# A change to a kernel

A Trainium2 kernel in raw Bass. Each change is traced through the code before it is run; then its result is given, and at the end why.

## The inputs

From the reference program:

~~~python
kernel_name = 'mk_flamingo_gated_d2_seqx_r4_b9f3e1'
~~~

The reference program's inputs, by name, type and shape:

~~~text
x: float32 [32, 112, 256]
ctx_512: float32 [32, 375, 128]
g_xattn: float32 [2]
g_ffn: float32 [2]
L0_xattn_Wq: float32 [256, 256]
L0_xattn_bq: float32 [256]
L0_xattn_Wk: float32 [128, 256]
L0_xattn_bk: float32 [256]
L0_xattn_Wv: float32 [128, 256]
L0_xattn_bv: float32 [256]
L0_xattn_Wo: float32 [256, 256]
L0_xattn_bo: float32 [256]
L0_ffn_wf: float32 [256, 256]
L0_ffn_uf: float32 [256, 256]
L0_ffn_bf: float32 [256]
L0_ffn_wi: float32 [256, 256]
L0_ffn_ui: float32 [256, 256]
L0_ffn_bi: float32 [256]
L0_ffn_wc: float32 [256, 256]
L0_ffn_uc: float32 [256, 256]
L0_ffn_bc: float32 [256]
L0_ffn_wo: float32 [256, 256]
L0_ffn_uo: float32 [256, 256]
L0_ffn_bo: float32 [256]
L0_ffn_in_c: float32 [256]
L1_xattn_Wq: float32 [256, 1024]
L1_xattn_Wk: float32 [128, 1024]
L1_xattn_Wv: float32 [128, 1024]
L1_xattn_Wo: float32 [1024, 256]
L1_xattn_bo: float32 [256]
L1_ffn_centroids: float32 [64, 256]
L1_ffn_expert_biases: float32 [64]
L1_ffn_Ws_up: float32 [256, 128]
L1_ffn_Ws_down: float32 [128, 256]
L1_ffn_W_up: float32 [64, 256, 128]
L1_ffn_W_down: float32 [64, 128, 256]
~~~

## The kernel

This version passes the check below. Parts that the changes do not touch are left out, as marked.

~~~python
import math
from contextlib import ExitStack
import concourse.bass as bass
from concourse import mybir
from concourse.alu_op_type import AluOpType as ALU
F32 = mybir.dt.float32
U32 = mybir.dt.uint32
I32 = mybir.dt.int32
ACT = mybir.ActivationFunctionType
AX = mybir.AxisListType.X
P = 128
LN_EPS = 1e-5
TOP_K = 8
# ... lines 14 to 24 left out
ORDER_C = [
    (0, "pre", "ctxT", "dve"), (1, "post", "va3", "dve"), (1, "own", "v10", "act"), (1, "own", "v11", "dve"),
# ... lines 27 to 59 left out
class Lanes:
    def __init__(self, order, n_seq):
        self.order, self.n_seq = order, n_seq
        self.lane = {name: lane for _, _, name, lane in order}
        self.n = {(lane, k): sum(x[1] == k and x[3] == lane for x in order)
                  for lane in set(self.lane.values()) for k in ("pre", "post", "own")}
    def before(self, i, name):
# ... lines 67 to 69 left out
        if const and i < 0:
            base, has = 0, {"pre"}
        elif const and i == 0:
            base, has = pre, {"pre", "own"}
        elif const and i == self.n_seq:
            base, has = self.n_seq * (pre + own) + (i - 1) * post, {"post"}
        else:
            base = i * (pre + own + post) + (pre - post)
            has = {"own", "post"} | ({"pre"} if not (const and i == self.n_seq - 1) else set())
        k = 0
        for _, kind, x, of in self.order:
            if x == name:
                return base + k
            k += kind in has and of == lane
        raise KeyError(name)
    def out(self, j, name):
        if isinstance(j, int) and j < 0:
            return 0
        kind = next(k for _, k, x, _ in self.order if x == name)
        return self.before(j + {"pre": -1, "post": 1, "own": 0}[kind], name) + 1
    def run(self, hooks, i, h, par, first=False, last=False):
        for slot, kind, name, _ in self.order:
# ... lines 92 to 107 left out
def bcast(v, n, p=P):
    return v.rearrange("(o n) -> o n", o=1).to_broadcast([p, n])
def seq(a, j):
    return a[bass.ds(j, 1)].rearrange("o q d -> (o q) d")
def flat(a):
    return a.rearrange("p a b -> p (a b)")
def experts_shape(t):
    NB, NQ, _ = t["x"].shape
    E = t["L1_ffn_W_up"].shape[0]
    cap = -(-NB * NQ // P) * P + P
    tiles = (TOP_K * NB * NQ + (P - 1) * E) // P
    return cap, -(-tiles // 16) * 16
def allocate(nc, es, t):
    def sb(name, shape):
        return es.enter_context(nc.sbuf_tensor(name, shape, F32))
    NB, NQ, D = t["x"].shape
    H = 16
    INNER = t["L1_xattn_Wq"].shape[1]
    E = t["L1_ffn_W_up"].shape[0]
# ... lines 127 to 141 left out
        chosen=sb("chosen", [NQ, E]),
# ... lines 143 to 145 left out
def allocate_a(nc, es, t):
    def sb(name, shape):
        return es.enter_context(nc.sbuf_tensor(name, shape, F32))
    NB, NQ, D = t["x"].shape
# ... lines 150 to 161 left out
def setup(nc, t, w, bank):
    NB, NQ, D = t["x"].shape
    H, CC = 16, D // P
    DK0 = D // H
    E = t["L1_ffn_W_up"].shape[0]
    with ExitStack() as es:
        def sb(name, shape):
            return es.enter_context(nc.sbuf_tensor(name, shape, F32))
        def sem(name):
            return es.enter_context(nc.semaphore(name))
        cen, bo_raw, g_raw = sb("cen", [E, D]), sb("bo_raw", [P, 2, D]), sb("g_raw", [P, 4])
        CAP, _ = experts_shape(t)
        region_i = es.enter_context(nc.sbuf_tensor("region_i", [P, E], I32))
        more = sem("more_consts")
        in_c, nat = sb("in_c", [P, CC]), sb("nat", [P, len(GATE_WEIGHTS), CC, D])
        rows_i = es.enter_context(nc.sbuf_tensor("rows_i", [P, 3], I32))
# ... lines 178 to 199 left out
        with nc.Block() as block:
            @block.sync
            def _(sp):
# ... lines 203 to 208 left out
            def _(pool):
# ... lines 210 to 215 left out
                nc.gpsimd.iota(region_i[:], pattern=[[CAP // 8, 64]], base=0, channel_multiplier=0).then_inc(more, 1)
                pool.wait_ge(consts, 2)
                nc.gpsimd.affine_select(out=ident[:], in_=ident[:], compare_op=ALU.not_equal, fill=1.0, base=0,
                                        pattern=[[-1, P]], channel_multiplier=1).then_inc(consts, 1)
                nc.gpsimd.iota(rows_i[:, 0:1], pattern=[[0, 1]], base=0, channel_multiplier=1).then_inc(halved, 1)
                pool.wait_ge(more, 4)
                nc.gpsimd.affine_select(out=w["earlier"][:], in_=w["earlier"][:], compare_op=ALU.is_gt, fill=0.0, base=0,
                                        pattern=[[1, P]], channel_multiplier=-1).then_inc(more, 1)
            @block.scalar
            def _(act):
# ... lines 226 to 230 left out
            def _(pe):
# ... lines 232 to 254 left out
            def _(dve):
# ... lines 256 to 274 left out
                nc.vector.tensor_scalar(w["half"][:, 1:2], rows_i[:, 2:3], float(DK0) ** -0.5, None, ALU.mult).then_inc(halved, 1)
                dve.wait_ge(halved, 4)
                nc.vector.tensor_scalar(w["half"][:, 0:1], w["half"][:, 1:2], -1.0, float(DK0) ** -0.5, ALU.mult, ALU.add).then_inc(halved, 1)
# ... lines 278 to 286 left out
def layer0_phase(nc, t, w, bank, x1pre_d, rows_d):
    x, ctx = t["x"], t["ctx_512"]
    NB, NQ, D = x.shape
    NK = ctx.shape[1]
    H, CC = 16, D // P
# ... lines 292 to 297 left out
    uses = Lanes(ORDER_A, NB)
# ... lines 299 to 313 left out
        return 2 * NT * i + mine, 2 * NT * i + n - mine
    def place(name):
        return [x for _, _, x, _ in uses.order].index(name)
    def later(*names):
        return max(names, key=place)
    for one, other in (("ctxT", "k0"), ("ctxT", "k1"), ("ctxT", "v01"), ("ctxT", "v2"), ("xT", "q"), ("va1", "wo"), ("wo", "lnT"),
                       ("lnT", "gate_f"), ("lnT", "gate_i"), ("lnT", "gate_g"), ("lnT", "h_in")):
        assert place(one) < place(other)
    last_post = later("gate_f", "gate_i", "gate_g", "h_in")
    with ExitStack() as es:
        def sb(name, shape):
            return es.enter_context(nc.sbuf_tensor(f"{name}_0", shape, F32))
        def sem(name):
            return es.enter_context(nc.semaphore(f"{name}_0"))
        kT = [sb(f"kT{n}", [P, CC, NK]) for n in range(2)]
        qT = [sb(f"qT{n}", [P, CC, 2, NQ]) for n in range(2)]
        ctxn = [sb(f"ctxn{n}", [P, KC, P]) for n in range(2)]
        ctxT = sb("ctxT", [P, NK])
        vals = [sb(f"vals{n}", [P, KC, H, 32]) for n in range(2)]
        xt = [sb(f"xt{n}", [NQ, D]) for n in range(2)]
        xres = [sb(f"xres{n}", [NQ, D]) for n in range(2)]
        xln, x1ln = sb("xln", [NQ, D]), sb("x1ln", [NQ, D])
        xT, x1T = sb("xT", [P, CC, NQ]), sb("x1T", [P, CC, NQ])
        stage = sb("stage", [NQ, 2 * D])
        E = t["L1_ffn_W_up"].shape[0]
# ... lines 339 to 346 stand in the diff
        stats, spare = sb("stats", [NQ, 2, 16]), sb("spare", [NQ, 2])
        nmax, rsum, rinv = sb("nmax", [NQ, 4]), sb("rsum", [NQ, 2, H]), sb("rinv", [NQ, H])
        rexp, rT = sb("rexp", [NQ, NV, P]), sb("rT", [P, NV, NQ])
        gates, upd = sb("gates", [P, 3, CC, NQ]), sb("upd", [P, 3, CC * NQ])
        x_in, ctx_in = ([sem(f"{a}{n}") for n in range(2)] for a in ("x_in", "ctx_in"))
        stored, weights_in = sem("stored"), sem("weights_in")
        scored, maxed, exped = sem("scored"), sem("maxed"), sem("exped")
        turned, kept_dve, kept_act = sem("turned"), sem("kept_dve"), sem("kept_act")
        inverted, expanded = sem("inverted"), sem("expanded")
        lane_full, lane_free = ({lane: sem(f"{lane}_lane_{a}") for lane in lane_bank} for a in ("full", "free"))
        x_stats, x_rstd, x_normed, xres_ready = sem("x_stats"), sem("x_rstd"), sem("x_normed"), sem("xres_ready")
        y_stats, y_rstd, y_normed = sem("y_stats"), sem("y_rstd"), sem("y_normed")
        spare_set, updated, padded, cf_made = sem("spare_set"), sem("updated"), sem("padded"), sem("cf_made")
        def wait_kept(eng, i, n):
            by_dve, by_act = kept(i, n)
            wait(eng, kept_dve, by_dve)
            wait(eng, kept_act, by_act)
        def freed(eng, j, name):
            wait(eng, lane_free[uses.lane[name]], uses.out(j, name))
        with nc.Block() as block:
            @block.sync
            def _(sp):
                def load(j, par):
                    wait(sp, x_normed, j - 1)
                    wait(sp, xres_ready, j - 1)
# ... lines 372 to 374 left out
                    rows = ctx[bass.ds(j, 1)].rearrange("o k d -> (o k) d")
# ... lines 376 to 390 left out
                def clear(row):
                    sp.dma_start(rows_d[bass.ds(row, P), :], nowhere[:]).then_inc(cleared, 16)
                def body(i, par, first, last):
# ... lines 394 to 397 left out
                    if not isinstance(i, int):
                        clear(i * (2 * CAP))
                        clear(i * (2 * CAP) + CAP)
                sp.wait_ge(nowhere_made, 2)
                walk(nc.sync, NB, body)
                store(NB - 1)
                sp.wait_ge(cleared, 16 * (E - 8))
# ... lines 405 to 407 left out
            def _(pe):
# ... lines 409 to 428 left out
                def left(mm, name):
                    mm.then_inc(lane_full[uses.lane[name]], 1)
                def values(v):
                    def f(i, par, n):
# ... lines 433 to 435 left out
                        for g in (2 * v, 2 * v + 1):
                            for c, (_, size) in enumerate(KEYS):
# ... lines 438 to 512 left out
                hooks = {"xT": transposed("xT", xln, x_normed), "ctxT": ctx_transposed, "wo": wo, "lnT": transposed("lnT", x1ln, y_normed),
# ... lines 514 to 542 left out
                mm.then_inc(lane_full["act"], 1)
            def full(eng, lane, n):
                eng.wait_ge(lane_full[lane], n + 1)
                return lane_bank[lane]
            def room_in_pT(eng, i, n):
                wait(eng, lane_full["dve"], uses.out(i - 1, f"va{n // 8}"))
            @block.scalar
            def _(act):
# ... lines 551 to 622 left out
            def _(dve):
# ... lines 624 to 631 left out
                def inverse(i, par, v):
# ... lines 633 to 637 left out
                    nc.vector.tensor_copy(rexp[:, v, :].rearrange("q (h d) -> q h d", d=DK),
                                          rinv[:, heads].unsqueeze(2).to_broadcast([NQ, H // NV, DK])).then_inc(expanded, 1)
# ... lines 640 to 645 left out
                def moments(src, st, j, counted):
                    nc.vector.bn_stats(st[:, 0:6], src).then_inc(counted, 1)
                    wait_apart(dve, counted, 3 * j + 1, spare)
                    nc.vector.bn_aggr(st[:, 6:8], st[:, 0:6]).then_inc(counted, 1)
                    dve.wait_ge(counted, 3 * j + 2)
                    nc.vector.tensor_scalar(st[:, 8:9], st[:, 7:8], LN_EPS, None, ALU.add).then_inc(counted, 1)
# ... lines 652 to 662 left out
                def norm_y(p):
                    norm(stage[:, 0:D], x1ln, stats[:, 1, :], p, y_rstd, y_normed)
# ... lines 665 to 670 left out
                def keep_v(cs):
                    def f(j, par, n):
# ... lines 673 to 675 left out
                        wait(dve, lane_full["dve"], uses.out(j - 2, "va1"))
# ... lines 677 to 751 left out
                    body(i, i % 2, i == 0, i == NB - 1)
                update(NB - 2)
                for _, kind, name, _ in uses.order:
                    if kind == "post" and name in hooks:
                        hooks[name](NB - 1, 1, uses.before(NB, name))
                    if name == "wo":
                        moments_y(NB - 1)
                        norm_y(NB - 1)
                update(NB - 1)
                full(dve, "act", uses.out(NB - 1, last_post))
                nc.vector.tensor_tensor(w["cf"][:NQ, :], lane_bank["act"][:NQ, :D], w["bo_ffn"][:NQ, :], ALU.add).then_inc(cf_made, 1)
                dve.wait_ge(cf_made, 1)
            @block.gpsimd
            def _(pool):
                def power(st, j, counted, rstd):
                    pool.wait_ge(counted, 3 * j + 3)
                    nc.gpsimd.tensor_tensor(st[:, 9:10], st[:, 8:9], w["neg_half"][:NQ, :], ALU.pow).then_inc(rstd, 1)
                def before(j, par):
                    power(stats[:, 0, :], j, x_stats, x_rstd)
                    pool.wait_ge(x_in[par], loads(j, par))
                    freed(pool, j - 2, "wo")
                    nc.gpsimd.tensor_tensor(xres[par][:], xt[par][:], w["tgbo"][0][:NQ, :], ALU.add).then_inc(xres_ready, 1)
                for n in range(2):
                    nc.gpsimd.memset(vals[n][:], 0.0).then_inc(padded, 1)
                nc.gpsimd.memset(prob[:, :, NK:], 0.0).then_inc(padded, 1)
# ... lines 777 to 799 stand in the diff
    NK = ctx.shape[1]
    H, CC = 16, D // P
    DK = t["L1_xattn_Wq"].shape[1] // H
    PAIRS = H * DK // P
    KEYS = key_chunks(NK)
    KC = len(KEYS)
    E = t["L1_ffn_W_up"].shape[0]
    NT = H // 4
    HALF = H * DK // 2
    assert D == 2 * P and ctx.shape[2] == P and 4 * NQ <= 512 and DK == 64 and HALF == 512
    uses = Lanes(ORDER_C, NB)
    s_bank, pt_bank = bank[0:4], bank[4:6]
    lane_bank = {"dve": bank[6], "act": bank[7]}
    ident, g_tanh = w["ident"], w["g_tanh"]
    RING = 8
    PT_RING = 8
    DVE_KEEPS = ()
    N_ROUTER = 11
    N_PLACED = 5 + TOP_K
    def loads(j, par):
        return (j - par) * 8 + 16
    def kept_by_dve(n):
        return n % 4 in DVE_KEEPS
    def place(name):
        return [x for _, _, x, _ in uses.order].index(name)
    def later(*names):
        return max(names, key=place)
    for one, other in ([("ctxT", f"k{p}") for p in range(PAIRS)] + [("ctxT", f"v0{c}") for c in range(KC)]
                       + [("xT", "q0"), ("xT", "q1"), ("va3", "wo"), ("wo", "lnT"), ("lnT", "router"), ("lnT", "shared_up"),
# ... lines 829 to 834 left out
    with ExitStack() as es:
        def sb(name, shape):
            return es.enter_context(nc.sbuf_tensor(f"{name}_1", shape, F32))
        def sem(name):
            return es.enter_context(nc.semaphore(f"{name}_1"))
        in_wup = pieces(wup)
        kT0, qT0, ctxT0 = in_wup([P, PAIRS, NK]), in_wup([P, PAIRS, NQ]), in_wup([P, NK])
        assert PAIRS * (NK + NQ) < E // 4 * D < PAIRS * (NK + NQ) + NK
        kT1, qT1 = in_wup([P, PAIRS, NK]), in_wup([P, PAIRS, NQ])
        ctxT1, ctxn0, ctxn1 = in_wup([P, NK]), in_wup([P, KC, P]), in_wup([P, KC, P])
        h_in, h_out, xln = in_wup([NQ, D]), in_wup([NQ, D]), in_wup([NQ, D])
        kT, qT, ctxT, ctxn = (kT0, kT1), (qT0, qT1), (ctxT0, ctxT1), (ctxn0, ctxn1)
        prob = in_wup([NQ, RING, KC * P])
        vals = in_wup([P, KC, H * DK])
        assert 2 * PAIRS * (NK + NQ) + 2 * NK + 2 * KC * P + 3 * D + RING * KC * P > E // 4 * 3 * D
        xt = [sb(f"xt{n}", [NQ, 2 * D]) for n in range(2)]
        xres = [sb(f"xres{n}", [NQ, D]) for n in range(2)]
        x1ln = sb("x1ln", [NQ, D])
        xT, x1T = sb("xT", [P, CC, NQ]), sb("x1T", [P, CC, NQ])
        stage, x3 = sb("stage", [NQ, D]), sb("x3", [NQ, D])
        pT = sb("pT", [P, PT_RING, KC * NQ])
        oT = [sb(f"oT{n}", [P, PAIRS, NQ]) for n in range(2)]
        stats, spare = sb("stats", [NQ, 2, 16]), sb("spare", [NQ, 2])
        nmax, rsum, rinv = sb("nmax", [NQ, 4]), sb("rsum", [NQ, 2, H]), sb("rinv", [NQ, H])
        rexp, rT = sb("rexp", [NQ, 2, 4 * DK]), sb("rT", [P, 2, 2 * NQ])
        rt, rts = sb("rt", [NQ, 8, E]), sb("rts", [NQ, 16])
        z, sig, hs = sb("z", [P, NQ]), sb("sig", [P, 2, NQ]), sb("hs", [P, NQ])
        placing, w8 = sb("placing", [NQ, 2 + TOP_K, E]), sb("w8", [NQ, 2 * TOP_K])
        slot_w = sb("slot_w", [NQ, TOP_K])
# ... lines 864 to 869 stand in the diff
        CH = -(-N // P)
        N_TABLE, N_MADE = 14 + 3 * CH, 15 + 4 * CH
        tiles_i, tiles = in_wq([P, 2, E]).bitcast(I32), in_wq([P, E])
        upto, picked, ahead, more = (in_wq([P, E]) for _ in range(4))
        final = in_wq([P, E + 1])
        tau_i, tau = in_wq([P, CH]).bitcast(I32), in_wq([P, CH])
        found, tab = in_wq([P, 4, CH]), in_wq([P, CH, 2]).bitcast(I32)
        overlaps = flat(pT[:])[:, TOP_K * (D + 2):TOP_K * (D + 2) + CH * P]
        counted, made, tau_made, spread = sem("counted"), sem("made"), sem("tau_made"), sem("spread")
        tab_out, tab_in, wup_in = sem("tab_out"), sem("tab_in"), sem("wup_in")
        x_in, ctx_in = ([sem(f"{a}{n}") for n in range(2)] for a in ("x_in", "ctx_in"))
        x3_out = sem("x3_out")
        scored, maxed, exped = sem("scored"), sem("maxed"), sem("exped")
        turned, kept_dve, kept_act = sem("turned"), sem("kept_dve"), sem("kept_act")
        inverted, expanded = sem("inverted"), sem("expanded")
        lane_full, lane_free = ({lane: sem(f"{lane}_lane_{a}") for lane in lane_bank} for a in ("full", "free"))
        x_stats, x_rstd, x_normed, xres_ready = sem("x_stats"), sem("x_rstd"), sem("x_normed"), sem("xres_ready")
        y_stats, y_rstd, y_normed = sem("y_stats"), sem("y_rstd"), sem("y_normed")
        spare_set, prob_padded = sem("spare_set"), sem("prob_padded")
        h_in_ready, h_ready, x2_ready = sem("h_in_ready"), sem("h_ready"), sem("x2_ready")
        routed, sig_exp, kept_rows = sem("routed"), sem("sig_exp"), sem("kept_rows")
        placed, scattered, shared, shared_exp = sem("placed"), sem("scattered"), sem("shared"), sem("shared_exp")
        wdn_in, numbered, renumbered, weighted = sem("wdn_in"), sem("numbered"), sem("renumbered"), sem("weighted")
        def wait_kept(eng, i, n):
            by_dve, by_act = kept(i, n)
            wait(eng, kept_dve, by_dve)
            wait(eng, kept_act, by_act)
# ... lines 897 to 903 left out
        with nc.Block(no_gpsimd_drain=True) as block:
            @block.sync
            def _(sp):
                def load(j, par):
# ... lines 908 to 912 left out
                    rows = ctx[bass.ds(j, 1)].rearrange("o k d -> (o k) d")
# ... lines 914 to 940 left out
                sp.wait_ge(lane_full["dve"], uses.out(NB - 1, "va3"))
# ... lines 942 to 952 left out
            def _(pe):
# ... lines 954 to 974 left out
                def left(mm, name):
                    mm.then_inc(lane_full[uses.lane[name]], 1)
                def values(g):
                    def f(i, par, n):
# ... lines 979 to 981 left out
                        for a in range(2):
                            for c, (_, size) in enumerate(KEYS):
# ... lines 984 to 1066 left out
                hooks = {"xT": transposed("xT", xln, x_normed), "ctxT": ctx_transposed, "wo": wo, "lnT": transposed("lnT", x1ln, y_normed),
# ... lines 1068 to 1080 left out
                    for g in range(NT):
                        n = 4 * g
                        uses.run(hooks, i, n, par, first, last)
                        next_scores(i, par, g, last)
                        uses.run(hooks, i, n + 1, par, first, last)
                        turn(i, n)
                        turn(i, n + 1)
                        uses.run(hooks, i, n + 2, par, first, last)
                        turn(i, n + 2)
                        turn(i, n + 3)
                        uses.run(hooks, i, n + 3, par, first, last)
                for i in range(NB):
                    body(i, i % 2, i == 0, i == NB - 1)
                def count():
                    pe.wait_ge(exped, H * NB)
                    pe.matmul(bank[0][:, :E], w["ones"][:NQ, :], w["chosen"][:], start=True, stop=False)
                    pe.matmul(bank[0][:, :E], w["ones"][:NQ, :], rt[:, 4, :], start=False, stop=True).then_inc(counted, 1)
                rank_alone = hooks["rank"]
                def rank_and_count(p, par, n):
                    rank_alone(p, par, n)
                    count()
                hooks["rank"] = rank_and_count
                uses.run(hooks, NB, None, 0, last=True)
                for c in range(CH):
                    pe.wait_ge(made, N_MADE - CH + c + 1)
# ... lines 1106 to 1112 stand in the diff
                return lane_bank[lane]
            def valued(eng, i, g):
                wait(eng, lane_full["dve"], uses.out(i, f"va{g}"))
            def room_in_pT(eng, i, n):
                g = n // 4 - PT_RING // 4
                valued(eng, i if g >= 0 else i - 1, g % NT)
            def room_in_vals(eng, j, half):
                valued(eng, j - 1, 2 * half + 1)
            @block.scalar
            def _(act):
                def exponentials(i, par, n):
                    r = n % 4
                    act.wait_ge(maxed, H * i + n + 1)
                    if n == 0:
                        wait(act, inverted, NT * (i - 1))
                    wait(act, turned, H * i + n + 1 - RING)
                    nc.scalar.activation(prob[:, n % RING, :NK], s_bank[r][:NQ, :NK], ACT.Exp, bias=nmax[:, r:r + 1],
                                         accum_out=rsum[:, par, n:n + 1]).then_inc(exped, 1)
                def keep_turned(i, n):
                    act.wait_ge(turned, H * i + n + 1)
                    room_in_pT(act, i, n)
                    nc.scalar.copy(pT[:, n % PT_RING, :], pt_bank[n % 2][:, :KC * NQ]).then_inc(kept_act, 1)
                def q(g):
                    def f(j, par, n):
                        misc = full(act, "act", n)
                        wait(act, scored, H * (j - 1))
                        nc.scalar.activation(flat(qT[par][:, 4 * g:4 * g + 4, :]), misc[:, :4 * NQ], ACT.Copy,
                                             scale=float(DK) ** -0.5).then_inc(lane_free["act"], 1)
# ... lines 1141 to 1182 left out
                    elif not last:
                        exponentials(i + 1, 1 - par, n + 4 - H)
                def tanhs(i, n, last):
                    if n == 0 and not last:
                        tanh_h(i + 1)
                def body(i, par, first, last):
                    for g in range(NT):
                        n = 4 * g
                        tanhs(i, n, last)
                        uses.run(hooks, i, n, par, first, last)
                        next_exponentials(i, par, n, last)
                        tanhs(i, n + 1, last)
                        uses.run(hooks, i, n + 1, par, first, last)
                        keep_turned(i, n)
                        keep_turned(i, n + 1)
                        next_exponentials(i, par, n + 1, last)
                        tanhs(i, n + 2, last)
                        uses.run(hooks, i, n + 2, par, first, last)
                        next_exponentials(i, par, n + 2, last)
                        next_exponentials(i, par, n + 3, last)
                        tanhs(i, n + 3, last)
                        uses.run(hooks, i, n + 3, par, first, last)
                        keep_turned(i, n + 2)
                        keep_turned(i, n + 3)
# ... lines 1207 to 1212 stand in the diff
                    r = n % 4
                    dve.wait_ge(scored, H * i + n + 1)
                    nc.vector.tensor_reduce(nmax[:, r:r + 1], s_bank[r][:NQ, :NK], AX, ALU.max, negate=True).then_inc(maxed, 1)
                def keep_turned(i, n):
                    dve.wait_ge(turned, H * i + n + 1)
                    room_in_pT(dve, i, n)
                    nc.vector.tensor_copy(pT[:, n % PT_RING, :], pt_bank[n % 2][:, :KC * NQ]).then_inc(kept_dve, 1)
                def inverse(i, par, g):
                    heads = slice(4 * g, 4 * g + 4)
                    dve.wait_ge(exped, H * i + 4 * g + 4)
                    nc.vector.reciprocal(rinv[:, heads], rsum[:, par, heads]).then_inc(inverted, 1)
                    dve.wait_ge(inverted, NT * i + g + 1)
                    freed(dve, i if g >= 2 else i - 1, f"r{(g - 2) % NT}")
                    nc.vector.tensor_copy(rexp[:, g % 2, :].rearrange("q (h d) -> q h d", d=DK),
                                          rinv[:, heads].unsqueeze(2).to_broadcast([NQ, 4, DK])).then_inc(expanded, 1)
                def normalise(g):
                    def f(i, par, n):
                        misc = full(dve, "dve", n)
                        freed(dve, i, f"r{g}")
                        nc.vector.tensor_tensor(flat(oT[par][:, 2 * g:2 * g + 2, :]), misc[:, :2 * NQ], rT[:, g % 2, :],
                                                ALU.mult).then_inc(lane_free["dve"], 1)
                    return f
                def moments(src, st, j, counted):
                    nc.vector.bn_stats(st[:, 0:6], src).then_inc(counted, 1)
                    wait_apart(dve, counted, 3 * j + 1, spare)
                    nc.vector.bn_aggr(st[:, 6:8], st[:, 0:6]).then_inc(counted, 1)
                    dve.wait_ge(counted, 3 * j + 2)
                    nc.vector.tensor_scalar(st[:, 8:9], st[:, 7:8], LN_EPS, None, ALU.add).then_inc(counted, 1)
# ... lines 1241 to 1259 left out
                def norm_y(p):
                    wait(dve, kept_rows, p)
                    norm(stage[:], x1ln, stats[:, 1, :], p, y_rstd, y_normed)
# ... lines 1263 to 1306 left out
                def choose(p):
                    step = counter(routed, N_ROUTER, p, 2)
                    step(nc.vector.max(rts[:, 0:TOP_K], rt[:, 2, :]))
                    step(nc.vector.match_replace(rt[:, 3, :], rts[:, 0:TOP_K], rt[:, 2, :], GONE))
# ... lines 1311 to 1323 left out
                def place_in(p, par, n):
# ... lines 1325 to 1329 left out
                    step(nc.vector.max(w8[:, 0:TOP_K], placing[:, 1, :]), False)
                def pick(p, ks):
                    for k in ks:
                        nc.vector.scalar_tensor_tensor(out=placing[:, 2 + k, :], in0=placing[:, 1, :], scalar=w8[:, k:k + 1], in1=rt[:, 6, :],
                                                       op0=ALU.is_equal, op1=ALU.mult,
                                                       accum_out=w8[:, TOP_K + k:TOP_K + k + 1]).then_inc(placed, 1)
                def place_end(p):
                    nc.vector.tensor_tensor(w["chosen"][:], w["chosen"][:], rt[:, 4, :], ALU.add).then_inc(placed, 1)
                    if p < NB - 1:
                        wait(dve, scattered, 16 * TOP_K * p)
                    nc.vector.tensor_scalar(ids[:] if p < NB - 1 else ids_last, w8[:, 0:TOP_K], -1.0, None, ALU.add).then_inc(placed, 1)
                    dve.wait_ge(placed, N_PLACED * p + N_PLACED - 1)
                    nc.vector.tensor_scalar(slot_w[:] if p < NB - 1 else slot_w_last, w8[:, TOP_K:], g_tanh[:NQ, 3:4], None, ALU.mult).then_inc(placed, 1)
# ... lines 1343 to 1361 left out
                parts_y = [(2, moments_y), (4, norm_y), (9, choose), (11, sigmoids), (12, weigh), (9, shared_silu),
                           (15, lambda p: pick(p, range(0, 2))), (14, lambda p: pick(p, range(2, 6))),
                           (13, lambda p: pick(p, range(6, 8))), (15, place_end)]
# ... lines 1365 to 1374 left out
                for _, part in parts_x:
# ... lines 1376 to 1416 left out
                def tile_counts():
                    dve.wait_ge(counted, 1)
                    dve.wait_ge(tau_made, 1)
                    step(nc.vector.memset(final[:, E:], float(E * CAP)))
                    step(nc.vector.tensor_copy(tau, tau_i))
                    step(nc.vector.tensor_scalar(tiles_i[:, 0, :], bank[0][:, :E], float(P - 1), None, ALU.add))
                    step(nc.vector.tensor_scalar(final[:, :E], bank[0][:, :E], -float(P), 0.0, ALU.add, ALU.max))
                    step(nc.vector.scalar_tensor_tensor(out=final[:, :E], in0=final[:, :E], scalar=-1.0, in1=w["region"][:], op0=ALU.add, op1=ALU.add))
                def tile_table():
# ... lines 1426 to 1428 left out
                    step(nc.vector.tensor_scalar(ahead, tiles, -float(P), float(CAP), ALU.mult, ALU.add))
                    step(nc.vector.tensor_tensor(more, final[:, 1:], final[:, :E], ALU.subtract))
                    for c in range(CH):
                        for to, of in enumerate((w["ones"][:, :E], ahead, more)):
                            step(nc.vector.scalar_tensor_tensor(out=picked, in0=upto, scalar=tau[:, c:c + 1], in1=of,
                                                                op0=ALU.is_le, op1=ALU.mult, accum_out=found[:, to, c:c + 1]))
                    step(nc.vector.tensor_scalar(tab[:, :, 0], found[:, 0, :], float(E - 1), None, ALU.min))
                    step(nc.vector.scalar_tensor_tensor(out=found[:, 3, :], in0=tau, scalar=float(P), in1=found[:, 1, :], op0=ALU.mult, op1=ALU.add))
                    step(nc.vector.scalar_tensor_tensor(out=found[:, 2, :], in0=found[:, 2, :], scalar=final[:, 0:1], in1=found[:, 3, :],
                                                        op0=ALU.add, op1=ALU.min))
                    step(nc.vector.tensor_copy(tab[:, :, 1], found[:, 2, :]))
                    assert done[0] == N_TABLE
                def overlapped():
                    step(nc.vector.tensor_tensor(found[:, 3, :], found[:, 3, :], found[:, 2, :], ALU.subtract))
                    for c in range(CH):
                        step(nc.vector.tensor_scalar(overlaps[:, c * P:(c + 1) * P], ident[:], found[:, 3, c:c + 1], None, ALU.mult))
                    assert done[0] == N_MADE
                    dve.wait_ge(spread, 1)
                    nc.vector.tensor_scalar(beyond, bank[1][:, :CH * P], tau[:, 0:1], float(NOWHERE), ALU.is_gt, ALU.mult)
                done = [0]
                post("va3")
                post("wo")
                moments_y(p)
                norm_y(p)
                post("lnT")
                post("router")
                choose(p)
# ... lines 1456 to 1464 stand in the diff
                overlapped()
            @block.gpsimd
            def _(pool):
                def power(st, j, counted, rstd):
                    pool.wait_ge(counted, 3 * j + 3)
                    nc.gpsimd.tensor_tensor(st[:, 9:10], st[:, 8:9], w["neg_half"][:NQ, :], ALU.pow).then_inc(rstd, 1)
                def residual_x(j, par):
                    pool.wait_ge(x2_ready, j + 1)
# ... lines 1473 to 1478 stand in the diff
                    if not (isinstance(p, int) and p == 0):
                        nc.gpsimd.tensor_scalar(rows[:, :, D], rows[:, :, D], float(NQ * TOP_K), None, ALU.add).then_inc(renumbered, 1)
                def weighted_rows(p):
                    if not (isinstance(p, int) and p == 0):
                        pool.wait_ge(renumbered, p)
                    pool.wait_ge(kept_rows, p + 1)
                    pool.wait_ge(placed, N_PLACED * (p + 1))
                    nc.gpsimd.tensor_copy(rows[:, :, D + 1], slot_w[:]).then_inc(weighted, 1)
                    pool.wait_ge(weighted, p + 1)
                def scatter(ks):
                    for k in ks:
                        nc.gpsimd.indirect_dma_start(rows_d, bass.IndirectOffsetOnAxis(ap=ids[:, k:k + 1], axis=0),
                                                     rows[:, k, :], None).then_inc(scattered, 16)
                def before(j, par):
                    power(stats[:, 0, :], j, x_stats, x_rstd)
                    residual_x(j, par)
                def after(p):
                    power(stats[:, 1, :], p, y_stats, y_rstd)
                    if not (isinstance(p, int) and p == 0):
                        weighted_rows(p - 1)
                        scatter(range(TOP_K))
                    fill(p)
                nc.gpsimd.iota(numbers[:], pattern=[[1, TOP_K]], base=0, channel_multiplier=TOP_K).then_inc(numbered, 1)
                pool.wait_ge(numbered, 1)
# ... lines 1503 to 1508 stand in the diff
                    if not first:
                        after(i - 1)
                for i in range(NB):
                    body(i, i % 2, i == 0, i == NB - 1)
                p = NB - 1
                nc.gpsimd.iota(tau_i, pattern=[[P, CH]], base=0, channel_multiplier=1).then_inc(tau_made, 1)
                weighted_rows(p - 1)
# ... lines 1516 to 1525 stand in the diff
                pool.wait_ge(placed, N_PLACED * (p + 1))
                nc.gpsimd.tensor_copy(rows_last[:, :, D + 1], slot_w_last).then_inc(weighted, 1)
                pool.wait_ge(weighted, p + 1)
                for k in range(TOP_K):
                    nc.gpsimd.indirect_dma_start(rows_d, bass.IndirectOffsetOnAxis(ap=ids_last[:, k:k + 1], axis=0),
                                                 rows_last[:, k, :], None).then_inc(scattered, 16)
                pool.wait_ge(scattered, 16 * TOP_K * NB)
def expert_phase(nc, t, w, bank, rows_d, results_d, x3_d, out, table, beyond, hid, wup, wdn):
    NB, NQ, D = t["x"].shape
    E = t["L1_ffn_W_up"].shape[0]
    CAP, N = experts_shape(t)
    RB = 8
    TURN = 16
    RES = 8
    DEST = 16
    CC = D // P
    with ExitStack() as es:
        def sem(name):
            return es.enter_context(nc.semaphore(name))
        def sb(name, shape):
            return es.enter_context(nc.sbuf_tensor(name, shape, F32))
        xr, xrT = sb("xr", [P, RB, D + 2]), sb("xrT", [P, 2, D])
        hidT = sb("hidT", [P, 2, P])
        res = sb("res", [P, RES, D])
# ... lines 1550 to 1553 left out
        dest = es.enter_context(nc.sbuf_tensor("dest", [P, DEST], U32))
# ... lines 1555 to 1558 left out
        assert OWN * P == NB * NQ and OWN % GROUP == 0 and TOP_K * D == 2 * RUN
        in_wup, in_wdn = pieces(wup), pieces(wdn)
        EACH = E * D // (2 * (RUN + GAP))
        got = [of([P, 2, RUN + GAP]) for of in (in_wup, in_wdn) for _ in range(EACH)]
# ... lines 1563 to 1585 left out
        def from_table(engine, n, column, most):
            return nc.values_load(table[0:1, bass.ds(n * 2 + column, 1)], engines=(engine,), min_val=0, max_val=most,
                                  skip_runtime_bounds_check_because="the table is made with a minimum against this bound")
        with nc.Block() as block:
            @block.sync
            def _(sp):
                def load(n, b):
                    wait(sp, res_made, n - RB + 1)
                    row = from_table(mybir.EngineType.SP, n, 1, E * CAP)
                    sp.dma_start(xr[:, b % RB, :], rows_d[bass.ds(row, P), :]).then_inc(x_in[b % RB], 16)
# ... lines 1596 to 1609 left out
            def _(pool):
                for n in range(N):
                    pool.wait_ge(res_made, n + 1)
                    nc.gpsimd.indirect_dma_start(results_d, bass.IndirectOffsetOnAxis(ap=dest[:, n % DEST:n % DEST + 1], axis=0),
# ... lines 1614 to 1618 left out
            def _(pe):
# ... lines 1620 to 1624 left out
                def up(n, b, e):
                    pe.wait_ge(xT_out, n + 1)
                    for c in range(CC):
                        mm = pe.matmul(bank[2 + b % 2][:, :P], xrT[:, b % 2, c * P:(c + 1) * P],
                                       wup[:, bass.ds(e, 1), c * P:(c + 1) * P].rearrange("p o f -> p (o f)"),
# ... lines 1630 to 1634 left out
                def down(n, b, e):
                    pe.wait_ge(hT_out, n + 1)
                    pe.matmul(bank[6 + b % 2][:, :D], hidT[:, b % 2, :], wdn[:, bass.ds(e, 1), :].rearrange("p o d -> p (o d)"),
                              start=True, stop=True).then_inc(downed, 1)
                def round(base):
                    experts = {}
                    def expert(b):
                        if b not in experts:
                            experts[b] = from_table(mybir.EngineType.PE, base + b, 0, E - 1)
                        return experts[b]
                    for b in range(TURN):
                        n = base + b
# ... lines 1647 to 1657 left out
                for _ in range(20):
# ... lines 1659 to 1670 left out
            def _(dve):
# ... lines 1672 to 1674 left out
                def keep_hT(n, b):
                    dve.wait_ge(h_turned, n + 1)
                    nc.vector.tensor_tensor(dest[:, b:b + 1], xr[:, b % RB, D:D + 1], beyond[:, bass.ds(n, 1)], ALU.add)
# ... lines 1678 to 1698 left out
            def _(act):
# ... lines 1700 to 1702 left out
                def keep_result(n, b):
                    wait(act, res_out[b % RES], passes(n, b, RES))
                    act.wait_ge(downed, n + 1)
                    nc.scalar.activation(res[:, b % RES, :], bank[6 + b % 2][:, :D], ACT.Copy, scale=xr[:, b % RB, D + 1:D + 2]).then_inc(res_made, 1)
# ... lines 1707 to 1726 left out
def build_kernel(nc, t, out):
    NB, NQ, D = t["x"].shape
    E = t["L1_ffn_W_up"].shape[0]
    CAP, N = experts_shape(t)
    x1pre_d = nc.dram_tensor("x1_and_h_in", [NB, NQ, 2 * D], F32).ap()
    x3_d = nc.dram_tensor("x3", [NB, NQ, D], F32).ap()
    rows_d = nc.dram_tensor("expert_rows", [E * CAP + P, D + 2], F32).ap()
    results_d = nc.dram_tensor("expert_results", [NB * NQ * TOP_K, D], F32).ap()
    table_d = nc.dram_tensor("tile_table", [-(-N // P) * P, 2], I32).ap()
    with ExitStack() as es:
        def sb(name, shape, dt=F32):
            return es.enter_context(nc.sbuf_tensor(name, shape, dt))
        bank = [es.enter_context(nc.psum_tensor(f"bank{n}", [P, 512], F32)) for n in range(BANKS)]
        w = allocate(nc, es, t)
        with ExitStack() as layer0:
            w |= allocate_a(nc, layer0, t)
            setup(nc, t, w, bank)
            layer0_phase(nc, t, w, bank, x1pre_d, rows_d)
        with ExitStack() as weights:
            wdn = weights.enter_context(nc.sbuf_tensor("wdn", [P, E, D], F32))
            wup = weights.enter_context(nc.sbuf_tensor("wup", [P, E, D], F32))
            in_wq = pieces(w["wq1"])
            table = in_wq([1, table_d.shape[0] * 2]).bitcast(I32)
            beyond, hid = in_wq([P, table_d.shape[0]]), in_wq([P, 2, P])
            layer1_phase(nc, t, w, bank, x1pre_d, rows_d, x3_d, wdn, wup, table_d, table, beyond, in_wq)
            expert_phase(nc, t, w, bank, rows_d, results_d, x3_d, out, table, beyond, hid, wup, wdn)
# ... lines 1753 to 1772 left out
~~~

## The check

Each version is built for the chip and then run in the instruction-level simulator with its race detector on. The run must end, and the outputs must be finite and agree with the reference within bounds. A version can fail by a data race, a semaphore race, a deadlock, NaN or inf, wrong values, a read of memory that it has not written, or a refusal by the build. The simulator fills memory that was never written with NaN and refuses most reads of bytes that still belong to an earlier tile.

## Change 1, to the kernel above

~~~diff
--- before.py
+++ after.py
@@ -339,8 +339,6 @@
         CAP, _ = experts_shape(t)
         nowhere, nowhere_made, cleared = sb("nowhere", [P, D + 2]), sem("nowhere_made"), sem("cleared")
         assert E == 2 * NB
-        by_pool = es.enter_context(nc.sbuf_tensor("cleared_rows", [P, 9], I32))
-        rows_known, cleared_by_pool = sem("rows_known"), sem("cleared_by_pool")
         prob = sb("prob", [NQ, RING, KC * P])
         pT = sb("pT", [P, PT_RING, KC * NQ])
         oT = [sb(f"oT{n}", [P, NV, NQ]) for n in range(2)]
@@ -777,23 +775,14 @@
                 nc.gpsimd.memset(nowhere[:], 0.0).then_inc(nowhere_made, 1)
                 pool.wait_ge(nowhere_made, 1)
                 nc.gpsimd.memset(nowhere[:, D:D + 1], float(NB * NQ * TOP_K)).then_inc(nowhere_made, 1)
-                nc.gpsimd.iota(by_pool[:, 0:4], pattern=[[CAP, 4]], base=0, channel_multiplier=1).then_inc(rows_known, 1)
-                nc.gpsimd.iota(by_pool[:, 4:9], pattern=[[CAP, 5]], base=(E - 4) * CAP, channel_multiplier=1).then_inc(rows_known, 1)
                 before(0, 0)
                 def body(i, par, first, last):
                     if not last:
                         before(i + 1, 1 - par)
-                    if first:
-                        pool.wait_ge(nowhere_made, 2)
-                        pool.wait_ge(rows_known, 2)
-                        for n in range(9):
-                            nc.gpsimd.indirect_dma_start(rows_d, bass.IndirectOffsetOnAxis(ap=by_pool[:, n:n + 1], axis=0),
-                                                         nowhere[:], None).then_inc(cleared_by_pool, 16)
                     if not first:
                         power(stats[:, 1, :], i - 1, y_stats, y_rstd)
                 walk(nc.gpsimd, NB, body)
                 power(stats[:, 1, :], NB - 1, y_stats, y_rstd)
-                pool.wait_ge(cleared_by_pool, 16 * 9)
 def layer1_phase(nc, t, w, bank, x1pre_d, rows_d, x3_d, wdn, wup, table_d, table, beyond, in_wq):
     x, ctx = t["x"], t["ctx_512"]
     NB, NQ, D = x.shape
@@ -864,6 +853,9 @@
         ids = es.enter_context(nc.sbuf_tensor("ids", [NQ, TOP_K], U32))
         numbers = es.enter_context(nc.sbuf_tensor("numbers", [NQ, TOP_K], I32))
         rows = sb("rows", [NQ, TOP_K, D + 2])
+        nowhere, nowhere_made = sb("nowhere", [P, D + 2]), sem("nowhere_made")
+        by_pool = es.enter_context(nc.sbuf_tensor("cleared_rows", [P, 9], I32))
+        rows_known, cleared = sem("rows_known"), sem("cleared")
         rows_last = flat(pT[:])[:NQ, :TOP_K * (D + 2)].rearrange("q (k d) -> q k d", k=TOP_K)
         ids_last, slot_w_last = in_wq([NQ, TOP_K]).bitcast(U32), in_wq([NQ, TOP_K])
         CAP, N = experts_shape(t)
@@ -1106,7 +1098,7 @@
                     mm = pe.matmul(bank[1][:, c * P:(c + 1) * P], w["ones"][:], overlaps[:, c * P:(c + 1) * P], start=True, stop=True)
                 mm.then_inc(spread, 1)
                 pe.wait_ge(weighted, NB)
-                for _ in range(70):
+                for _ in range(36):
                     pe.transpose(bank[0][:, :P], ident[:], ident[:])
             def full(eng, lane, n):
                 eng.wait_ge(lane_full[lane], n + 1)
@@ -1207,6 +1199,10 @@
                 for i in range(NB):
                     body(i, i % 2, i == 0, i == NB - 1)
                 uses.run(hooks, NB, None, 0, last=True)
+                p = NB - 1
+                act.wait_ge(lane_full["dve"], uses.out(p, "va3"))
+                act.wait_ge(y_normed, p + 1)
+                nc.scalar.activation(rows_last[:, :, 0:D], x1ln[:].unsqueeze(1).to_broadcast([NQ, TOP_K, D]), ACT.Copy).then_inc(kept_rows, 1)
             @block.vector
             def _(dve):
                 def maximum(i, n):
@@ -1456,9 +1452,10 @@
                 sigmoids(p)
                 weigh(p)
                 post("rank")
+                pick(p, range(TOP_K))
+                dve.wait_ge(counted, 1)
+                place_end(p)
                 tile_counts()
-                pick(p, range(TOP_K))
-                place_end(p)
                 tile_table()
                 shared_silu(p)
                 post("shared_down")
@@ -1473,6 +1470,8 @@
                     freed(pool, j - 2, "wo")
                     nc.gpsimd.tensor_tensor(xres[par][:], xt[par][:, 0:D], w["tgbo"][1][:NQ, :], ALU.add).then_inc(xres_ready, 1)
                 def fill(p):
+                    if p == 0:
+                        pool.wait_ge(cleared, 16 * 13)
                     pool.wait_ge(y_normed, p + 1)
                     wait(pool, scattered, 16 * TOP_K * p)
                     nc.gpsimd.tensor_copy(rows[:, :, 0:D], x1ln[:].unsqueeze(1).to_broadcast([NQ, TOP_K, D])).then_inc(kept_rows, 1)
@@ -1503,6 +1502,18 @@
                 nc.gpsimd.tensor_copy(rows[:, :, D], numbers[:]).then_inc(numbered, 1)
                 pool.wait_ge(numbered, 2)
                 before(0, 0)
+                nc.gpsimd.memset(nowhere[:], 0.0).then_inc(nowhere_made, 1)
+                nc.gpsimd.iota(by_pool[:, 0:4], pattern=[[CAP, 4]], base=0, channel_multiplier=1).then_inc(rows_known, 1)
+                nc.gpsimd.iota(by_pool[:, 4:9], pattern=[[CAP, 5]], base=(E - 4) * CAP, channel_multiplier=1).then_inc(rows_known, 1)
+                pool.wait_ge(nowhere_made, 1)
+                nc.gpsimd.memset(nowhere[:, D:D + 1], float(NB * NQ * TOP_K)).then_inc(nowhere_made, 1)
+                pool.wait_ge(nowhere_made, 2)
+                pool.wait_ge(rows_known, 2)
+                for n in range(13):
+                    if n == 9:
+                        pool.wait_ge(cleared, 16 * 9)
+                    nc.gpsimd.indirect_dma_start(rows_d, bass.IndirectOffsetOnAxis(ap=by_pool[:, n % 9:n % 9 + 1], axis=0),
+                                                 nowhere[:], None).then_inc(cleared, 16)
                 def body(i, par, first, last):
                     if not last:
                         before(i + 1, 1 - par)
@@ -1516,10 +1527,6 @@
                 scatter(range(TOP_K // 2))
                 power(stats[:, 1, :], p, y_stats, y_rstd)
                 scatter(range(TOP_K // 2, TOP_K))
-                wait_kept(pool, p, H)
-                pool.wait_ge(lane_full["dve"], uses.out(p, "va3"))
-                pool.wait_ge(y_normed, p + 1)
-                nc.gpsimd.tensor_copy(rows_last[:, :, 0:D], x1ln[:].unsqueeze(1).to_broadcast([NQ, TOP_K, D])).then_inc(kept_rows, 1)
                 nc.gpsimd.tensor_scalar(rows_last[:, :, D], rows[:, :, D], float(NQ * TOP_K), None, ALU.add).then_inc(renumbered, 1)
                 pool.wait_ge(renumbered, p)
                 pool.wait_ge(kept_rows, p + 1)
~~~

### Trace

1. Hunks in order.
- Layer 0 allocation: `by_pool`, `rows_known`, `cleared_by_pool` go.
- Layer 0 Pool: two iotas, nine indirect clears and their final wait go.
- Layer 1 allocation: `nowhere` [128, D+2], `by_pool` [128, 9] I32, sems `nowhere_made`, `rows_known`, `cleared`.
- PE tail: 70 dummy transposes into `bank[0]` become 36.
- ACT tail: waits for `va3` and `y_normed`, then writes `rows_last[:, :, 0:D]` and increments `kept_rows`.
- DVE tail: `pick`, a wait on `counted`, `place_end`, then `tile_counts`.
- Pool `fill`: waits `cleared` 208 when p is 0.
- Pool prologue: memsets, iotas, 13 indirect clears.
- Pool tail: three waits and the copy into `rows_last` go.

2. Layer 0 without the clears. SP waits for `nowhere_made` 2, and both memsets remain, the second behind `pool.wait_ge(nowhere_made, 1)`. SP clears two regions per non-integer trip and waits for `16 * (E - 8)`, so E-8 regions stay with SP. The four first and four last regions, plus the row block at E*CAP, are the nine removed ones. All waits on `cleared_by_pool` go with its increments.

3. Clears in layer 1. The first iota gives 0, CAP, 2CAP, 3CAP plus the partition; the second gives (E-4)CAP up to E*CAP plus the partition. The highest row is E*CAP+127, inside the E*CAP+P rows of `rows_d`. `nowhere` is zeroed, a wait follows, column D is set, then `nowhere_made` 2 and `rows_known` 2 are awaited before any DMA. Trips n=0..8 use columns 0..8. At n=9 the wait is 144, exactly nine full DMAs, so the shared count cannot be filled by a tenth. Trips 9..12 use columns 0..3 again: the same rows with the same bytes, and the first writes have landed. No write overlap is open.

4. Can a scatter reach `rows_d` before a clear? The layer 1 loop is `for i in range(NB)`, so p is an integer. `after(0)` calls `fill(0)`, which waits `cleared` 208 = 16*13. Its first scatter comes in `after(1)`, on the same issuing queue. The Trainium skill's page "DMA: Bandwidth & Descriptors" states that data has landed only at the full increment; 208 is the full count. Closed. Nothing that the clears wait for depends on `fill(0)` or on what follows it, so there is no cycle.

5. Names and space. `nowhere_1` and the sems carry a suffix; `cleared_rows` has lost its layer 0 owner. The growth is 1032+36 bytes per partition if D=256. The full total cannot be formed with allocations left out.

6. ACT's new write. `rows_last` is a view of `pT`, elements 0..2063. Have all uses of `pT` ended? `DVE_KEEPS = ()`, so ACT makes every kept copy. PE reads them in `va0`..`va3`, and ACT waits for `uses.out(p, "va3")`. PE finishes matmuls in program order. The wait lines in `values` are left out; the removed `wait_kept` could have mattered only if PE did not wait for those copies, and it has to read them. `x1ln` is complete at `y_normed` p+1. The operands are fp32 SBUF, Copy with a broadcast input, NQ partitions: a legal ScalarE form.

7. Semaphore `kept_rows` now has two incrementing engines. Pool gives NB-1 increments in fills 0..NB-2. Can ACT's increment arrive earlier? ACT needs `y_normed` NB, which `norm_y(NB-1)` gives after `wait(dve, kept_rows, p)` with p=NB-1. All Pool increments therefore precede ACT's, and Pool's last wait for NB needs ACT's. Closed. ACT's final post hooks need DVE and PE progress; neither printed tail waits on `kept_rows` NB before that progress. PE's `weighted` wait comes after `spread`.

8. Pool's `tensor_scalar(rows_last[:, :, D], ...)` lost its own waits, yet this column is also in `pT`. What holds it? The preceding `power(stats[:, 1, :], p, y_stats, y_rstd)` waits `y_stats` 3p+3. DVE makes those counts in `moments_y(p)`, after `post("va3")`, whose `full` waits for the last `va3` matmul. That orders PE's reads, and through them ACT's copies, before Pool's write. It now runs beside ACT's write of columns 0..D-1 of the same rows: the bytes are disjoint, interleaved with stride D+2. It is a conflict only for a check on bounding ranges. `renumbered` reaches NB-2 plus 1 = p, as awaited.

9. PE. Transposes overwrite `bank[0]`, which `tile_counts` reads. PE first waits for `made` up to N_MADE, later than every tile_counts step, so moving tile_counts later is safe. The number 36 carries no semaphore.

10. DVE reorder, the `chosen` side. `place_end` adds to `w["chosen"]`; `count()` reads it on PE. The new `dve.wait_ge(counted, 1)` stands before `place_end`. Closed. `placed` still totals 13 per image, and the wait for `N_PLACED * p + N_PLACED - 1` still covers all eight picks before `slot_w_last`.

11. DVE reorder, the `w8` side. `place_in`, run by `post("rank")`, ends with `step(nc.vector.max(w8[:, 0:TOP_K], placing[:, 1, :]), False)`. What does False turn off? The instruction is emitted while the argument is evaluated, so `step` can add a wait only after it. In `choose`, `step(max rts)` is followed at once by a match_replace reading `rts`, so the default form waits afterwards. False therefore reads as no wait after this max; the body of `counter` is left out.

12. Who waits for that max before `pick`? Formerly `tile_counts()` stood between: its steps on DVE, such as the memset of `final` and the copy of `tau`, each waited for their own completion, which on the in-order queue also covered the earlier max. Now the next printed instruction is pick's `scalar_tensor_tensor(... in0=placing[:, 1, :], scalar=w8[:, k:k + 1] ...)`, with k=0. Its pointer scalar is a byte range the preceding DVE instruction wrote. `pick` contains no wait, and `dve.wait_ge(counted, 1)` comes after it and is a PE event. The Trainium skill's page "VectorE: DVE Perf Modes" states that the DRAIN does not make a same-engine read after write safe, and that a [P,1] operand taken from the preceding instruction was read stale.

13. Does the loop answer it? There picks run in `parts_y` slots 13, 14, 15. The slot of the rank hook and what waits lie there are left out, so the printed lines do not prove the adjacency safe. `post` is left out as well; a wait inside it would close the gap.

14. Weighing. The clears close at `cleared` 208, ACT's write at `va3` and `y_normed`, and `kept_rows` through `norm_y`. The fault met first is the write of `w8` by max against its read by the first pick, once the waits of `tile_counts` no longer stand between; it holds on every schedule if `post` adds no wait. The interleaved columns of `rows_last` are a lesser risk. The forecast is a data race on `w8`, with real doubt from the omitted helpers.

Verdict before the run: it fails with a data race (chance of passing: 45 in 100).

### Result

The version passed the check.

## Why change 1 passed

A near version failed with a data race:

~~~text
RaceCondition: Single-core race (core 0)
WRITE(chosen) without proper synchronization with prior op READ(chosen) which is PE instruction #10596, but this WRITE is only synchronized with PE instructions through #10595.
Prior Instruction I-24463 :  PE Matmult wait:S[exped_1]>=512 out=[dt.float32@bank0_set:[[512, 128], [1, 64]]] in=[dt.float32@chosen_set:[[64, 112], [1, 64]], dt.float32@ones_set:[[128, 112], [1, 128]]] start_tensor_calc=True stop_tensor_calc=False tile_size=(128, 128) tile_position=(0, 0) 
[cut]
~~~

From that version to this one:

~~~diff
--- before.py
+++ after.py
@@ -1454,4 +1454,5 @@
                 post("rank")
                 pick(p, range(TOP_K))
+                dve.wait_ge(counted, 1)
                 place_end(p)
                 tile_counts()
~~~

`place_end` writes `w["chosen"]` in place, while PE's `count()` reads it as the moving operand of its first matmul. Before the change, `tile_counts()` stood ahead of `pick` and `place_end`, and its opening `dve.wait_ge(counted, 1)` protected that write. The change puts `place_end(p)` ahead of `tile_counts()` and keeps the order with its own `dve.wait_ge(counted, 1)`.

The increment of `counted` sits on the second matmul, which reads `rt[:, 4, :]`. The Trainium skill's page "TensorE: Matmul & The Clock Gate" says matmuls start and complete in program order, so one increment on the last also covers the first. That rule and the placement of the wait decide the case.

The near version lacks only this line. Its message names the write of `chosen` against PE's read, a Matmult with `stop_tensor_calc=False`, operands `chosen_set` and `ones_set`, and a wait `exped_1>=512`. This is the first matmul of `count()`, behind `pe.wait_ge(exped, H * NB)`, and DVE was ordered only through the PE instruction before it.

The moved clears hold too: 13 DMAs of 16 give 208, and `fill(0)` awaits `16 * 13` before any scatter. On `kept_rows`, Pool's increments precede ACT's through `norm_y`.

On a chip. No chip run of this version is shown, and a pass in the simulator leaves that open.

The trace in hindsight. Step 14 and the verdict went wrong, because they rested on the unproved readings of steps 11 and 12. From `step(nc.vector.max(w8[:, 0:TOP_K], placing[:, 1, :]), False)` step 11 took `False` to mean that no wait follows the max, an inference from how `choose` looks. Step 12 then took the steps of `tile_counts()` for the protection, also through a helper whose body is left out. Step 13 noted that a wait inside `post` would close the gap, yet step 14 ranked the race first. The race detector found no such race in this run.

The printed lines never established that pair as unordered: `pick` follows `post("rank")`, whose body is left out, and the meaning of the flag was assumed. What they did establish was the pair on `chosen`, which the reordering exposes and the diff closes on a printed line. Step 10 had this right, though it did not say that `counted` is raised by the second matmul and covers the first by PE's order. The forecast should have rested there. The lesser risk of step 14, interleaved columns of `rows_last`, was also no fault: the bytes are disjoint, as step 8 says.

To carry over. When a block is moved ahead of the one whose opening wait protected it, list that block's writes, find the other engine's readers, and check that the wait moved along and that its increment covers every one of those reads. Do not rank a race first on a guessed meaning of a helper's flag.
